# Reordering of the per-group work on TensorE, ScalarE and VectorE in the pipelined first part (GNN layer, gating, expert-weight transposes)

A Trainium2 kernel in raw Bass, reviewed for correctness before it was run.

## The reference

~~~python
import numpy as np
import jax
import jax.numpy as jnp
def _softmax(x, axis=-1):
    return jax.nn.softmax(x, axis=axis)
def _gelu(x):
    return jax.nn.gelu(x, approximate=True)
def _silu(x):
    return jax.nn.silu(x)
def _sigmoid(x):
    return jax.nn.sigmoid(x)
def _layernorm(x, axis=-1, eps=1e-05):
    m = jnp.mean(x, axis=axis, keepdims=True)
    v = jnp.var(x, axis=axis, keepdims=True)
    return (x - m) / jnp.sqrt(v + eps)
def _scatter_add(tgt, idx, src, axis=0):
    return tgt.at[idx].add(src)
def _segment_sum(src, seg, n):
    return jax.ops.segment_sum(src, seg, n)
kernel_name = 'mk_adj_ffn_d1_adj_r2_1599d5'
def setup_inputs(seed: int=0):
    np.random.seed(seed)
    _w = jnp.asarray
    def _rec_inputs():
        import jax
        import jax.numpy as jnp
        _gk = jax.random.key(seed)
        x = -0.0002928 + 1 * jax.random.normal(jax.random.fold_in(_gk, 1), (8, 1024, 128), jnp.float32)
        _a = jax.random.bernoulli(jax.random.fold_in(_gk, 2), 0.00195312, (8, 1024, 1024))
        _a = jnp.logical_or(_a, jnp.swapaxes(_a, -1, -2))
        _a = jnp.logical_or(_a, jnp.eye(1024, dtype=bool))
        _af = _a.astype(jnp.float32)
        _af = _af * jax.random.uniform(jax.random.fold_in(_gk, 3), (8, 1024, 1024), jnp.float32, 0.05, 1)
        adj = _af
        return (x, adj)
    x, adj = _rec_inputs()
    def _L0_gnn_setup():
        import jax, jax.numpy as jnp
        import numpy as np
        B, N, D, H = (8, 1024, 128, 512)
        RMS_EPS = 1e-06
        def _rmsnorm(h, w, eps=RMS_EPS):
            var = jnp.mean(jnp.square(h), axis=-1, keepdims=True)
            return h * jax.lax.rsqrt(var + eps) * w
        key = jax.random.key(seed)
        ks = jax.random.split(key, 5)
        x = jax.random.normal(ks[0], (B, N, D), dtype=jnp.float32)
        adjacency = jax.random.uniform(ks[1], (B, N, N), dtype=jnp.float32)
        epsilon = jnp.zeros((), dtype=jnp.float32)
        W1 = jax.random.normal(ks[2], (D, H), dtype=jnp.float32) * (1.0 / np.sqrt(D))
        b1 = jnp.zeros((H,), dtype=jnp.float32)
        rms_weight = jnp.ones((H,), dtype=jnp.float32)
        W2 = jax.random.normal(ks[3], (H, D), dtype=jnp.float32) * (1.0 / np.sqrt(H))
        b2 = jnp.zeros((D,), dtype=jnp.float32)
        return {'x': x, 'adjacency': adjacency, 'epsilon': epsilon, 'W1': W1, 'b1': b1, 'rms_weight': rms_weight, 'W2': W2, 'b2': b2}
    _L0_gnn_all = _L0_gnn_setup()
    _L0_gnn_in = {k: v for k, v in _L0_gnn_all.items() if k in ('epsilon', 'W1', 'b1', 'rms_weight', 'W2', 'b2')}
    del _L0_gnn_all
    def _L0_ffn_setup():
        import jax, jax.numpy as jnp
        import numpy as np
        B, S, D, H, E, K = (8, 4096, 128, 512, 8, 2)
        key = jax.random.key(seed)
        ks = jax.random.split(key, 7)
        s_in = 1.0 / np.sqrt(D)
        s_hid = 1.0 / np.sqrt(H)
        return {'x': jax.random.normal(ks[0], (B, S, D), dtype=jnp.float32), 'Wg': jax.random.uniform(ks[1], (E, D), jnp.float32, -s_in, s_in), 'bg': jax.random.uniform(ks[2], (E,), jnp.float32, -s_in, s_in), 'W1': jax.random.uniform(ks[3], (E, H, D), jnp.float32, -s_in, s_in), 'b1': jax.random.uniform(ks[4], (E, H), jnp.float32, -s_in, s_in), 'W2': jax.random.uniform(ks[5], (E, D, H), jnp.float32, -s_hid, s_hid), 'b2': jax.random.uniform(ks[6], (E, D), jnp.float32, -s_hid, s_hid)}
    _L0_ffn_all = _L0_ffn_setup()
    _L0_ffn_in = {k: v for k, v in _L0_ffn_all.items() if k in ('Wg', 'bg', 'W1', 'b1', 'W2', 'b2')}
    del _L0_ffn_all
    return {'x': x, 'adj': adj, 'L0_gnn_epsilon': _L0_gnn_in['epsilon'], 'L0_gnn_W1': _L0_gnn_in['W1'], 'L0_gnn_b1': _L0_gnn_in['b1'], 'L0_gnn_rms_weight': _L0_gnn_in['rms_weight'], 'L0_gnn_W2': _L0_gnn_in['W2'], 'L0_gnn_b2': _L0_gnn_in['b2'], 'L0_ffn_Wg': _L0_ffn_in['Wg'], 'L0_ffn_bg': _L0_ffn_in['bg'], 'L0_ffn_W1': _L0_ffn_in['W1'], 'L0_ffn_b1': _L0_ffn_in['b1'], 'L0_ffn_W2': _L0_ffn_in['W2'], 'L0_ffn_b2': _L0_ffn_in['b2']}
def reference(x, adj, L0_gnn_epsilon, L0_gnn_W1, L0_gnn_b1, L0_gnn_rms_weight, L0_gnn_W2, L0_gnn_b2, L0_ffn_Wg, L0_ffn_bg, L0_ffn_W1, L0_ffn_b1, L0_ffn_W2, L0_ffn_b2):
    import jax
    import jax.numpy as jnp
    def _L0_gnn_ref(x, adjacency, epsilon, W1, b1, rms_weight, W2, b2):
        import jax, jax.numpy as jnp
        import numpy as np
        B, N, D, H = (8, 1024, 128, 512)
        RMS_EPS = 1e-06
        def _rmsnorm(h, w, eps=RMS_EPS):
            var = jnp.mean(jnp.square(h), axis=-1, keepdims=True)
            return h * jax.lax.rsqrt(var + eps) * w
        neighbor_sum = jnp.einsum('bnm,bmd->bnd', adjacency, x)
        agg = epsilon * x + neighbor_sum
        h = jnp.einsum('bnd,dh->bnh', agg, W1) + b1
        h = jax.nn.silu(_rmsnorm(h, rms_weight))
        out = jnp.einsum('bnh,hd->bnd', h, W2) + b2
        return out
    def _L0_ffn_ref(x, Wg, bg, W1, b1, W2, b2):
        import jax, jax.numpy as jnp
        import numpy as np
        B, S, D, H, E, K = (8, 4096, 128, 512, 8, 2)
        gate_scores = jnp.einsum('bsd,ed->bse', x, Wg) + bg
        topk_scores, topk_idx = jax.lax.top_k(gate_scores, K)
        topk_probs = jax.nn.softmax(topk_scores, axis=-1)
        combine = jnp.sum(topk_probs[..., None] * jax.nn.one_hot(topk_idx, E, dtype=x.dtype), axis=-2)
        out = jnp.zeros_like(x)
        for e in range(E):
            h = jax.nn.relu(jnp.einsum('bsd,hd->bsh', x, W1[e]) + b1[e])
            y = jnp.einsum('bsh,dh->bsd', h, W2[e]) + b2[e]
            out = out + combine[..., e:e + 1] * y
        return out
    x = x + _L0_gnn_ref(_layernorm(x, axis=-1), adj, L0_gnn_epsilon, L0_gnn_W1, L0_gnn_b1, L0_gnn_rms_weight, L0_gnn_W2, L0_gnn_b2)
    x = x + _L0_ffn_ref(_layernorm(x, axis=-1), L0_ffn_Wg, L0_ffn_bg, L0_ffn_W1, L0_ffn_b1, L0_ffn_W2, L0_ffn_b2)
    return x
_drawn_inputs = setup_inputs
def setup_inputs(seed=0):
    import zlib
    import numpy as np
    out = dict(_drawn_inputs(seed))
    spreads = {'L0_gnn_b1': (0.0, 0.1), 'L0_gnn_rms_weight': (1.0, 0.2), 'L0_gnn_b2': (0.0, 0.1)}
    factors = {'L0_ffn_b1': 4.563, 'L0_ffn_b2': 3.608}
    for name, (base, spread) in spreads.items():
        noise = np.random.default_rng([zlib.crc32(name.encode()), seed]).standard_normal(out[name].shape)
        drawn = base * np.exp(spread * noise) if base else spread * noise
        out[name] = jnp.asarray(drawn.astype(out[name].dtype))
    for name, factor in factors.items():
        out[name] = (out[name] * factor).astype(out[name].dtype)
    return out
~~~

## The kernel before

This version passed the check below.

Parts that the change does not touch are left out, as marked.

~~~python
from contextlib import ExitStack
import numpy as np
import concourse.bass as bass
from concourse import mybir
FP32 = mybir.dt.float32
FP32R = mybir.dt.float32r
BF16 = mybir.dt.bfloat16
I32 = mybir.dt.int32
ALU = mybir.AluOpType
ACT = mybir.ActivationFunctionType
AX = mybir.AxisListType
P = 128
TILE = 384
def build(nc, x, adj, eps, W1, b1, rms_w, W2, b2, Wg, bg, F1, fb1, F2, fb2, out):
    B, N, D = x.shape
    H = W1.shape[1]
    E = Wg.shape[0]
    TOK = B * N
    NT = TOK // P
    TPB = N // P
    GT = 4
    GTOK = GT * P
    NG = NT // GT
    GPB = TPB // GT
    assert GPB == 2
    HC = H // P
    J = TILE // P
    NTILE = (2 * TOK + E * (TILE - 1)) // TILE
    MAXT = -(-TOK // TILE)
    R = TOK + TILE
    SPARE = NTILE - -(-2 * TOK // TILE)
    ID, GAP, CHOICE = D, D + 1, D + 2
    ROW = D + 3
    CW1, CB1, CW2, CB2 = 0, H, H + HC, H + HC + H
    WROW = CB2 + D
    BIG = 3.0e38
    slots = nc.dram_tensor("slots", [E * R + SPARE * TILE, ROW], FP32, kind="Internal").ap()
    ctx = ExitStack()
    with ctx:
        def sb(name, shape, dt=FP32):
            return ctx.enter_context(nc.sbuf_tensor(name, shape, dt))
        def sem(name):
            return ctx.enter_context(nc.semaphore(name))
# ... lines 44 to 54 left out
        siluT = sb("siluT", [P, HC, GTOK])
        rows = [sb(f"rows{i}", [P, 2, GT, ROW]) for i in range(2)]
        xn2T = sb("xn2T", [P, GTOK])
        weights = sb("weights", [P, E, WROW])
# ... lines 59 to 65 left out
        NS = HC + E * HC + E
# ... lines 67 to 133 left out
        def bank(name):
            return ctx.enter_context(nc.psum_tensor(name, [P, 512], FP32))
# ... lines 136 to 140 left out
        s_x0 = sem("x0_in")
        s_xr = sem("x_rest_in")
        s_adj = [sem(f"adj_in_sem{i}") for i in range(2)]
        s_const = sem("const_in")
# ... lines 145 to 161 left out
        s_W1l = sem("W1_lo_ready")
        s_xs = sem("x_second_in")
        s_mm = sem("adj_product_done")
        s_xn = sem("xn_ready")
        s_agg = sem("aggT_ready")
# ... lines 167 to 179 left out
        s_rs2 = sem("ln2_rstd_ready")
        s_row1 = sem("rows_first_ready")
        s_row2 = sem("rows_second_ready")
        s_xT = sem("xn2_transposed")
        s_xTc = sem("xn2T_ready")
# ... lines 185 to 194 left out
        s_dve2 = sem("dve_share_order")
        s_turn_dve = sem("dve_turns")
        s_spare = sem("spare_rows_filled")
        s_tails = sem("tails_filled")
# ... lines 199 to 221 left out
        def wait(eng, s, v):
            if not (isinstance(v, int) and v <= 0):
                eng.wait_ge(s, v)
        class Order:
# ... lines 226 to 233 left out
            def end(self):
                assert self.k <= self.links, self.k
                if self.k < self.links:
                    self.eng.sem_inc(self.s, self.links - self.k)
        def first_part(eng, step, last):
            def peeled(g):
# ... lines 240 to 242 left out
            with eng.Fori(2, B - 1) as b:
                for par in range(2):
                    step(b * 2 + par, par, b)
            for g in range(NG - 2, last + 1):
                peeled(g)
        def has(g, lag):
            return not isinstance(g, int) or 0 <= g - lag < NG
        LOOPED = (NTILE - 4) // 4
        def second_part(eng, step, lag):
# ... lines 252 to 260 left out
        def turn(t, k, n):
            return (t - k % n) // n if isinstance(t, int) else None
        block = ctx.enter_context(nc.Block())
        def fill_tails(eng, experts):
# ... lines 265 to 269 left out
        def _(sp):
# ... lines 271 to 273 left out
            sp.dma_start(adj_in[1][:, :, :], adj_g[1]).then_inc(s_adj[1], 16)
            sp.dma_start(x_all[:, TPB:2 * TPB, :], x_t[:, TPB:2 * TPB, :]).then_inc(s_xs, 16)
            sp.wait_ge(s_const, 16 * 9)
            sp.dma_start(x_all[:, 2 * TPB:NT, :], x_t[:, 2 * TPB:NT, :]).then_inc(s_xr, 16)
            def load_group(b):
                for par in range(2):
                    g = b * 2 + par
                    sp.wait_ge(s_tp, b * (2 * TPB) + (par - 1) * TPB)
                    src = adj_g[g] if isinstance(g, int) else adj_g[bass.ds(g, 1)].rearrange("o p t m -> (o p) t m")
                    sp.dma_start(adj_in[par][:, :, :], src).then_inc(s_adj[par], 16)
                    if has(g, 4):
                        store_x1(g - 4)
            def store_x1(q):
                sp.wait_ge(s_x1, q + 1)
                a, z = q * GT, (q + 1) * GT
                dst, src = ((out_t[:, a:z, :], x_all[:, a:z, :]) if isinstance(q, int) else
                            (out_t[:, bass.ds(a, GT), :], x_all[:, bass.ds(a, GT), :]))
                sp.dma_start(dst, src).then_inc(s_stored, 16)
            load_group(1)
            with sp.Fori(2, B) as b:
                load_group(b)
            sp.wait_ge(s_tp, TPB * (NG - 1))
            sp.dma_start(F1raw, F1.rearrange("e (c p) d -> p (e c) d", p=P)).then_inc(s_F1, 16)
            sp.wait_ge(s_tp, TPB * NG)
            sp.dma_start(F2raw, F2.rearrange("e d h -> d e h")).then_inc(s_F2, 16)
            for q in range(NG - 4, NG):
                store_x1(q)
            sp.wait_ge(s_table, 1)
            fill_tails(sp, range(0, E // 2))
            sp.wait_ge(s_tails, 16 * E)
            sp.wait_ge(s_spare, 16 * (SPARE + 1))
            sp.wait_ge(s_scat[0], 16 * GT * NG)
            sp.wait_ge(s_scat[1], 16 * GT * NG)
            sp.wait_ge(s_wTa, 2 * E)
            sp.wait_ge(s_fb1c, 1)
# ... lines 309 to 325 left out
        def _(pe):
            pe.wait_ge(s_ident, 1)
            def expert_weights(n):
                e = n // 2
                wait(pe, s_wTa, n - 1)
                for c in range(HC):
                    src = F2raw[:, e, c * P:(c + 1) * P] if n % 2 else F1raw[:, e * HC + c, :]
                    ins = pe.transpose(ps_t[n % 2][:, c * P:(c + 1) * P], src, ident[:, :])
                ins.then_inc(s_wT, 1)
# ... lines 335 to 346 left out
            def step(g, par, b):
                def M(m):
                    if has(g, 0):
                        if par == 0 and m % (TPB // 2) == 0:
                            pe.wait_ge(s_xl, b * 2 + m // (TPB // 2) + 1)
                        pe.wait_ge(s_lo, TPB * g + m + 1)
                        ins = three_passes(ps_agg[par][:, :], xn_hi[:, m, :], xn_lo[:, m, :],
                                           adjT_hi[m % 2][:, :], adjT_lo[m % 2][:, :],
                                           start=(m == 0), stop=(m == TPB - 1))
                        ins.then_inc(s_mm, 1)
                        if m + 2 < TPB:
                            transpose_rows(par, m + 2)
                        elif has(g, -1):
                            if m + 2 == TPB:
                                pe.wait_ge(s_epsadd, 4 * g + 8)
                            transpose_rows(1 - par, m + 2 - TPB)
                def first_layer(tiles):
                    q = g - 1
                    for j in tiles:
                        if j < 2:
                            wait(pe, s_silu, 4 * q - 1 + j)
                        else:
                            pe.wait_ge(s_hb, 4 * q + j - 1)
                        js = slice(j * P, (j + 1) * P)
                        three_passes(ps_h[j % 2][:, :], aggT_hi[:, js], aggT_lo[:, js], W1_hi[:, :], W1_lo[:, :],
                                     start=True, stop=True).then_inc(s_h, 1)
                def transpose_hidden(chunks):
                    q = g - 1
                    for c in chunks:
                        if c >= 2:
                            pe.wait_ge(s_silu, 4 * q + c - 1)
                        for j in range(GT):
                            ins = pe.transpose(ps_h[c % 2][:, j * P:(j + 1) * P],
                                               hn[:, j, c * P:(c + 1) * P], ident[:, :])
                        ins.then_inc(s_hT, 1)
                if has(g, 1):
                    pe.wait_ge(s_agg, g)
                    if isinstance(g, int) and g == 1:
                        pe.wait_ge(s_W1l, 1)
                    first_layer((0, 1))
                M(0)
                if has(g, 1):
                    first_layer((2, 3))
                M(1)
                M(2)
                if has(g, 2):
                    q = g - 2
                    pe.wait_ge(s_row1, q + 1)
                    for j in range(GT):
                        ins = pe.transpose(ps_y[:, j * P:(j + 1) * P], rows[par][:, 0, j, 0:D], ident[:, :])
                    ins.then_inc(s_xT, 1)
                if isinstance(g, int) and g == NG + 1:
                    for n in range(E, 2 * E):
                        expert_weights(n)
                M(3)
                if has(g, 2):
                    q = g - 2
                    pe.wait_ge(s_xTc, q + 1)
                    if isinstance(q, int) and q == 0:
                        pe.wait_ge(s_smallc, 1)
                    wait(pe, s_base, q)
                    for j in range(GT):
                        ins = pe.matmul(ps_g[:, j * E:(j + 1) * E], xn2T[:, j * P:(j + 1) * P], WgT,
                                        start=True, stop=True)
                    ins.then_inc(s_gate, 1)
                M(4)
                if has(g, 1):
                    pe.wait_ge(s_hn, g)
                    transpose_hidden((0, 1))
                M(5)
                if has(g, 1):
                    transpose_hidden((2, 3))
                M(6)
                M(7)
                if has(g, 2):
                    q = g - 2
                    pe.wait_ge(s_both, q + 1)
                    pe.matmul(ps_g[:, 0:(GT + 1) * E], earlier[:, :],
                              both[:, :, :].rearrange("p t e -> p (t e)"), start=True, stop=False)
                    for j in range(GT):
                        n = GT - j
                        ins = pe.matmul(ps_g[:, (j + 1) * E:(GT + 1) * E].rearrange("p (n e) -> p n e", e=E),
                                        ones[:, :], both[:, j:j + 1, :].broadcast_to([P, n, E]),
                                        start=False, stop=(j == GT - 1))
                    ins.then_inc(s_rank, 1)
                if has(g, 1):
                    q = g - 1
                    pe.wait_ge(s_silu, 4 * q + 4)
                    wait(pe, s_x1, q)
                    for j in range(GT):
                        for c in range(HC):
                            ins = pe.matmul(ps_y[:, j * P:(j + 1) * P], siluT[:, c, j * P:(j + 1) * P],
                                            W2s[:, c, :], start=(c == 0), stop=(c == HC - 1))
                    ins.then_inc(s_y, 1)
                if isinstance(g, int) and g == NG:
                    pe.wait_ge(s_F1, 16)
                    pe.wait_ge(s_F2, 16)
                    pe.wait_ge(s_lo, TPB * NG)
                    for n in range(E):
                        expert_weights(n)
                if isinstance(g, int) and g == 0:
                    pe.wait_ge(s_const, 16 * 9)
                    pe.transpose(ps_g[:, 0:NS], small[:, :], ident[0:NS, 0:NS]).then_inc(s_smallT, 1)
            first_part(pe, step, NG + 1)
            ps_e = [ps_t[0], ps_t[1]]
            ps_1 = [ps_agg[0], ps_h[0], ps_h[1], ps_agg[1]]
            ps_2 = [ps_y, ps_g]
            def tile(t, k):
                if live(t, 0):
                    pe.wait_ge(s_slot[k], 16 * (t // 4 + 1) if isinstance(t, int) else t * 4 + (16 - 4 * k))
                    wait(pe, s_eTc, t - 1)
                    for j in range(J):
                        ins = pe.transpose(ps_e[k % 2][:, j * P:(j + 1) * P], slot[k][:, j, 0:D], ident[:, :])
                    ins.then_inc(s_eT, 1)
                if live(t, 1):
                    u, ku = t - 1, (k - 1) % 4
                    pe.wait_ge(s_eTc, u + 1)
                    pe.wait_ge(s_wcur[ku],
                               16 * (u // 4 + 1) if isinstance(u, int) else u * 4 + (16 - 4 * ku))
                    for c in range(HC):
                        wait(pe, s_reluD if c % 2 else s_reluA, 2 * (u - 1) + c // 2 + 1)
                        pe.matmul(ps_1[c][:, 0:TILE], wcur[ku][:, CW1 + c * P:CW1 + (c + 1) * P],
                                  xeT[ku % 2][:, :], start=True, stop=True).then_inc(s_l1, 1)
# ... lines 470 to 482 left out
        def _(act):
# ... lines 484 to 494 left out
            def copy_weights(n):
                act.wait_ge(s_wT, n + 1)
                at = CW2 if n % 2 else CW1
                act.activation(weights[:, n // 2, at:at + H], ps_t[n % 2][:, :], ACT.Copy).then_inc(s_wTa, 1)
            def high_half(b, i):
                act.wait_ge(s_xn, b + 1)
                h = slice(i * (TPB // 2), (i + 1) * (TPB // 2))
                act.activation(xn_hi[:, h, :], xn[:, h, :], ACT.Copy).then_inc(s_xh, 1)
            def high_part(n, m):
                act.wait_ge(s_tp, n + 1)
                act.activation(adjT_hi[m % 2][:, :], ps_t[m % 2][:, :], ACT.Copy).then_inc(s_hi, 1)
            high_half(0, 0)
            high_half(0, 1)
            high_part(0, 0)
            high_part(1, 1)
            def step(g, par, b):
                def evac(m):
                    if has(g, 0 if m < TPB else -1):
                        high_part(TPB * g + m, m)
                def square(j):
                    if has(g, 1):
                        if j == 0:
                            wait(act, s_rms, g - 1)
                            wait(act, s_hT, 4 * (g - 1))
                        act.wait_ge(s_hb, 4 * (g - 1) + j + 1)
                        act.activation(hn[:, j, :], hb[:, j, :], ACT.Square,
                                       accum_out=ss[:, j:j + 1]).then_inc(s_ss, 1)
                def silu(c):
                    if has(g, 1):
                        if c == 0:
                            wait(act, s_y, g - 1)
                        act.wait_ge(s_hT, 4 * (g - 1) + c + 1)
                        act.activation(siluT[:, c, :], ps_h[c % 2][:, :], ACT.Silu,
                                       scale=rmsT[:, c:c + 1]).then_inc(s_silu, 1)
                evac(2)
                square(0)
                square(1)
                evac(3)
                square(2)
                square(3)
                evac(4)
                if has(g, 2):
                    q = g - 2
                    act.wait_ge(s_xT, q + 1)
                    wait(act, s_gate, q)
                    act.activation(xn2T[:, :], ps_y[:, :], ACT.Copy).then_inc(s_xTc, 1)
                if isinstance(g, int) and g == NG + 1:
                    for n in range(E, 2 * E):
                        copy_weights(n)
                evac(5)
                if isinstance(g, int) and g == 0:
                    act.wait_ge(s_const, 16 * 9)
                    act.activation(W1_hi[:, :], W1_raw, ACT.Copy).then_inc(s_W1h, 1)
                if isinstance(g, int) and g == 1:
                    act.wait_ge(s_smallc, 1)
                    act.activation(weights[:, :, CB1:CB1 + HC], fb1T.rearrange("p (e c) -> p e c", c=HC),
                                   ACT.Copy).then_inc(s_fb1c, 1)
                if par == 1 and has(g, -1):
                    act.wait_ge(s_mm, TPB * g + TPB // 2)
                    high_half(b + 1, 0)
                evac(6)
                silu(0)
                silu(1)
                evac(7)
                silu(2)
                silu(3)
                evac(8)
                if has(g, 2):
                    q = g - 2
                    act.wait_ge(s_row1, q + 1)
                    act.activation(rows[par][:, 1, :, 0:D], rows[par][:, 0, :, 0:D], ACT.Copy).then_inc(s_row2, 1)
                evac(9)
                if has(g, 0):
                    act.wait_ge(s_mm, TPB * g + TPB)
                    act.activation(aggT_hi[:, :], ps_agg[par][:, :], ACT.Copy).then_inc(s_aggh, 1)
                if par == 1 and has(g, -1):
                    high_half(b + 1, 1)
                if isinstance(g, int) and g == NG:
                    for n in range(E):
                        copy_weights(n)
            first_part(act, step, NG + 1)
            act.wait_ge(s_table, 1)
            fill_tails(act, range(E // 2, E))
            ps_1 = [ps_agg[0], ps_h[0], ps_h[1], ps_agg[1]]
            def tile(t, k):
                if live(t, 0):
                    act.wait_ge(s_slot[k], 16 * (t // 4 + 1) if isinstance(t, int) else t * 4 + (16 - 4 * k))
                    wait(act, s_share, t - 3)
                    act.activation(share_e[k][:, :], slot[k][:, :, GAP], ACT.Exp).then_inc(s_exp, 1)
                if live(t, 1):
                    u, ku = t - 1, (k - 1) % 4
                    for c in (0, 2):
                        act.wait_ge(s_l1, 4 * u + c + 1)
                        wait(act, s_l2, u - 1)
                        act.activation(hT[ku % 2][:, c, :], ps_1[c][:, 0:TILE], ACT.Relu,
                                       bias=wcur[ku][:, CB1 + c:CB1 + c + 1]).then_inc(s_reluA, 1)
                if live(t, 2):
                    u, ku = t - 2, (k - 2) % 4
                    act.wait_ge(s_share, u + 1)
                    act.wait_ge(s_yb, u + 1)
                    wait(act, s_ysc[ku], (u // 4) * 16 * J if isinstance(u, int) else (u - ku) * (4 * J))
                    for j in range(J):
                        ins = act.activation(ye[ku][:, j, :], yb[ku % 2][:, j, :], ACT.Copy, scale=share[ku][:, j:j + 1])
                    ins.then_inc(s_ye, 1)
            second_part(act, tile, 2)
        @block.gpsimd
        def _(pool):
            order = Order(pool, s_pool, 4)
            order.step(0)
            pool.memset(ident[:, :], 0.0)
            pool.memset(minus_half[:, :], -0.5)
            pool.memset(ln_eps[:, :], 1e-5)
# ... lines 607 to 616 left out
            for i in range(2):
                for c in range(2):
                    pool.memset(rows[i][:, c, :, CHOICE:CHOICE + 1], float(c))
            pool.iota(falling[:, :, :], [[0, GT], [-1, E]], base=E, channel_multiplier=0,
                      allow_small_or_imprecise_dtypes=True)
# ... lines 622 to 642 left out
            def x_plus_b2(b):
                xv = x_all[:, bass.ds(b * TPB, TPB), :] if not isinstance(b, int) else x_all[:, b * TPB:(b + 1) * TPB, :]
                pool.tensor_tensor(xv, xv, b2s[:, None, :].broadcast_to([P, TPB, D]), ALU.add).then_inc(s_xb, 1)
            pool.wait_ge(s_mv1, 1)
# ... lines 647 to 655 left out
            def scatter_rows(g, par, c):
                for j in range(GT):
                    pool.indirect_dma_start(
                        out=slots, out_offset=bass.IndirectOffsetOnAxis(ap=dest[1 - par][:, c, j:j + 1], axis=0),
                        in_=rows[1 - par][:, c, j, :], in_offset=None,
                        bounds_check=E * R - 1, oob_is_err=True).then_inc(s_scat[1 - par], 16)
            def step(g, par, b):
                order.step((g + 1) * 4)
                if has(g, 3):
                    pool.wait_ge(s_dest, g - 2)
                    pool.wait_ge(s_row2, g - 2)
                if has(g, 1):
                    q = g - 1
# ... lines 669 to 671 left out
                if has(g, -1):
                    add_eps(g + 1, 1 - par, b + par)
                if isinstance(g, int) and g == 0:
                    pool.wait_ge(s_const, 16 * 9)
                if par == 0 and has(g, 0):
                    pool.wait_ge(s_xn, b + 1)
                    pool.sem_inc(s_turn, 1)
                    x_plus_b2(b)
                if has(g, 3):
                    for c in range(2):
                        if not (isinstance(g, int) and g == NG + 1 and c == 0):
                            scatter_rows(g, par, c)
                if isinstance(g, int) and g == NG:
                    pool.wait_ge(s_dest, g - 1)
                    pool.wait_ge(s_row2, g - 1)
                    scatter_rows(g + 1, 1 - par, 0)
                if par == 0 and has(g, -2):
                    pool.wait_ge(s_mv1, b + 2)
                    inv_sqrt(mv1[:, :, 1], ln_eps, ve1[:, :], rstd1[:, :], TPB, s_rs1)
                if has(g, 1):
                    q = g - 1
                    pool.wait_ge(s_mv2, q + 1)
                    wait(pool, s_row1, q)
                    inv_sqrt(mv2[:, :, 1], ln_eps, ve2[:, :], rstd2[:, :], GT, s_rs2)
                order.end()
            first_part(pool, step, NG + 2)
            pool.wait_ge(s_stored, 16 * NG)
            pool.wait_ge(s_spare, 16 * (SPARE + 1))
            def add_results(t, k):
                if live(t, 2):
# ... lines 702 to 704 left out
                    prev = u - 1
                    if not (isinstance(u, int) and u == 0):
                        pool.wait_ge(s_ysc[(ku - 1) % 4],
                                     (prev // 4 + 1) * 16 * J if isinstance(u, int)
                                     else prev * (4 * J) + (4 - (ku - 1) % 4) * (4 * J))
                    pool.sem_inc(s_turn, 1)
                    for j in range(J):
                        pool.indirect_dma_start(
# ... lines 713 to 719 left out
        def _(dve):
            order = Order(dve, s_dve, 21)
            order.step(0)
            def token_tile(t):
                return x_all[:, t, :] if isinstance(t, int) else x_all[:, bass.ds(t, 1), :].rearrange("p o d -> p (o d)")
            def ln1_stats(b):
                for j in range(TPB):
                    ins = dve.bn_stats(st1[:, j, :], token_tile(b * TPB + j))
                order.link(ins)
                wait(dve, s_rs1, b)
            def ln1_aggregate(b):
                for j in range(TPB):
                    ins = dve.bn_aggr(mv1[:, j, :], st1[:, j, :])
                ins.then_inc(s_mv1, 1)
            def ln1_norm(b):
                dve.wait_ge(s_rs1, b + 1)
                for j in range(TPB):
# ... lines 737 to 739 left out
            dve.wait_ge(s_x0, 16)
            ln1_stats(0)
            ln1_aggregate(0)
            dve.wait_ge(s_made, 1)
            dve.tensor_copy(base[:, :], base0[:, :])
            dve.tensor_scalar(upto[:, :, :], upto[:, :, :], 0.0, None, ALU.is_ge)
            ln1_norm(0)
            def low_half(b, i):
                dve.wait_ge(s_xh, b * 2 + i + 1)
                h = slice(i * (TPB // 2), (i + 1) * (TPB // 2))
                dve.tensor_tensor(xn_lo[:, h, :], xn[:, h, :], xn_hi[:, h, :].bitcast(FP32),
                                  ALU.subtract).then_inc(s_xl, 1)
            def low_part(n, m):
                dve.wait_ge(s_hi, n + 1)
                dve.tensor_tensor(adjT_lo[m % 2][:, :], ps_t[m % 2][:, :], adjT_hi[m % 2][:, :].bitcast(FP32),
                                  ALU.subtract).then_inc(s_lo, 1)
            low_half(0, 0)
            low_half(0, 1)
            low_part(0, 0)
            low_part(1, 1)
            order.end()
            def step(g, par, b):
                order.step((g + 1) * 21)
                def evac(m):
                    if has(g, 0 if m < TPB else -1):
                        low_part(TPB * g + m, m)
                def add_b1(tiles):
                    if has(g, 1):
                        for j in tiles:
                            dve.wait_ge(s_h, 4 * (g - 1) + j + 1)
                            dve.tensor_tensor(hb[:, j, :], ps_h[j % 2][:, :], b1s[:, :], ALU.add).then_inc(s_hb, 1)
                def best(c, src):
                    order.link(dve.reduce_max(top[:, c, :], src[:, :, :], AX.X))
                    order.link(dve.tensor_tensor(tied[:, :, :], src[:, :, :],
                                                 top[:, c, :, None].broadcast_to([P, GT, E]), ALU.is_equal))
                    order.link(dve.tensor_tensor(tied[:, :, :], tied[:, :, :], falling[:, :, :], ALU.mult))
                    order.link(dve.reduce_max(first_of[:, c, :], tied[:, :, :], AX.X))
                    order.link(dve.tensor_tensor(onehot[:, c, :, :], falling[:, :, :],
                                                 first_of[:, c, :, None].broadcast_to([P, GT, E]), ALU.is_equal))
                add_b1((0, 1))
                evac(2)
                add_b1((2, 3))
                evac(3)
                if has(g, 2):
                    q = g - 2
                    wait(dve, s_scat[par], (q // 2) * 128 if isinstance(q, int) else (q - par) * 64)
                    ids = token_id[:, q * GT:(q + 1) * GT] if isinstance(q, int) else token_id[:, bass.ds(q * GT, GT)]
                    dve.tensor_copy(rows[par][:, :, :, ID], ids[:, None, :].broadcast_to([P, 2, GT]))
                    dve.wait_ge(s_rs2, q + 1)
                    for j in range(GT):
                        ins = dve.tensor_scalar(rows[par][:, 0, j, 0:D], token_tile(q * GT + j), mv2[:, j, 0:1],
                                                rstd2[:, j:j + 1], ALU.subtract, ALU.mult)
                    ins.then_inc(s_row1, 1)
                evac(4)
                if par == 1 and has(g, -1):
                    ln1_norm(b + 1)
                if isinstance(g, int) and g == 0:
                    dve.wait_ge(s_W1h, 1)
                    dve.tensor_tensor(W1_lo[:, :], W1_raw, W1_hi[:, :].bitcast(FP32), ALU.subtract).then_inc(s_W1l, 1)
                evac(5)
                if has(g, 1):
                    q = g - 1
                    dve.wait_ge(s_rms, q + 1)
                    wait(dve, s_hT, 4 * q)
                    for j in range(GT):
                        ins = dve.tensor_scalar(hn[:, j, :], hb[:, j, :], rms_rstd[:, j:j + 1], float(H) ** 0.5,
                                                ALU.mult, ALU.mult)
                    ins.then_inc(s_hn, 1)
                if par == 1 and has(g, -1):
                    low_half(b + 1, 0)
                evac(6)
                if has(g, 2):
                    q = g - 2
                    dve.wait_ge(s_gate, q + 1)
                    order.link(dve.tensor_tensor(score[:, :, :], ps_g[:, 0:GT * E].rearrange("p (t e) -> p t e", e=E),
                                                 bgs[:, None, :].broadcast_to([P, GT, E]), ALU.add))
                    best(0, score)
                evac(7)
                if has(g, 2):
                    order.link(dve.scalar_tensor_tensor(rest[:, :, :], onehot[:, 0, :, :], -BIG, score[:, :, :],
                                                        ALU.mult, ALU.add))
                    best(1, rest)
                    dve.tensor_tensor(both[:, 0:GT, :], onehot[:, 0, :, :], onehot[:, 1, :, :], ALU.add).then_inc(s_both, 1)
                    order.link(dve.tensor_tensor(rows[par][:, :, :, GAP], top[:, 1, None, :].broadcast_to([P, 2, GT]),
                                                 top[:, 0, None, :].broadcast_to([P, 2, GT]), ALU.subtract))
                evac(8)
                if par == 0 and has(g, -2):
                    if isinstance(b, int) and b <= 1:
                        dve.wait_ge(s_xs if b == 0 else s_xr, 16)
                    ln1_stats(b + 1)
                    dve.sem_inc(s_turn_dve, 1)
                    ln1_aggregate(b + 1)
                evac(9)
                if has(g, 0):
                    dve.wait_ge(s_aggh, g + 1)
                    dve.tensor_tensor(aggT_lo[:, :], ps_agg[par][:, :], aggT_hi[:, :].bitcast(FP32),
                                      ALU.subtract).then_inc(s_agg, 1)
                if par == 1 and has(g, -1):
                    low_half(b + 1, 1)
                if has(g, 2):
                    q = g - 2
                    dve.wait_ge(s_rank, q + 1)
                    order.link(dve.tensor_tensor(place[:, :, :], ps_g[:, 0:GT * E].rearrange("p (t e) -> p t e", e=E),
                                                 base[:, None, :].broadcast_to([P, GT, E]), ALU.add))
                    dve.tensor_tensor(base[:, :], base[:, :], ps_g[:, GT * E:(GT + 1) * E], ALU.add).then_inc(s_base, 1)
                    order.link(dve.tensor_tensor(picked[:, :, :, :], onehot[:, :, :, :],
                                                 place[:, None, :, :].broadcast_to([P, 2, GT, E]), ALU.mult))
                    wait(dve, s_scat[par], (q // 2) * 128 if isinstance(q, int) else (q - par) * 64)
                    with nc.allow_low_precision(reason="sums of whole numbers below 2**24, one of them not zero"):
                        dve.tensor_reduce(dest[par][:, :, :].rearrange("p c t -> p (c t)"),
                                          picked[:, :, :, :].rearrange("p c t e -> p (c t) e"),
                                          AX.X, ALU.add).then_inc(s_dest, 1)
                if has(g, 1):
                    q = g - 1
                    dve.wait_ge(s_y, q + 1)
                    dve.wait_ge(s_xb, b + par)
                    xv = x_all[:, q * GT:(q + 1) * GT, :] if isinstance(q, int) else x_all[:, bass.ds(q * GT, GT), :]
                    dve.tensor_tensor(xv, ps_y[:, :].rearrange("p (t d) -> p t d", d=D), xv, ALU.add).then_inc(s_x1, 1)
                    dve.wait_ge(s_x1, g)
                    dve.sem_inc(s_turn_dve, 1)
                if isinstance(g, int) and g == 0:
                    dve.wait_ge(s_smallT, 1)
                    dve.tensor_copy(smallT[:, :], ps_g[:, 0:NS]).then_inc(s_smallc, 1)
                if has(g, 1):
                    q = g - 1
                    for j in range(GT):
                        ins = dve.bn_stats(st2[:, j, :], token_tile(q * GT + j))
                    order.link(ins)
                    dve.sem_inc(s_turn_dve, 1)
                    for j in range(GT):
                        ins = dve.bn_aggr(mv2[:, j, :], st2[:, j, :])
                    ins.then_inc(s_mv2, 1)
                order.end()
            first_part(dve, step, NG + 1)
            order.step((NG + 3) * 21)
            dve.wait_ge(s_base, NG)
            dve.tensor_copy(tail[:, :], base[0:1, :])
            order.link(dve.tensor_tensor(t_cnt[:, :], base[0:1, :], base0[0:1, :], ALU.subtract))
            order.link(dve.tensor_tensor(t_gt[:, :, :], t_cnt[:, :, None].broadcast_to([1, E, MAXT]), step_k[:, :, :], ALU.is_gt))
            order.link(dve.tensor_reduce(t_nt[:, :], t_gt[:, :, :], AX.X, ALU.add))
            order.link(dve.tensor_tensor(t_m[:, :, :], t_nt[:, None, :].broadcast_to([1, E, E]), upto[:, :, :], ALU.mult))
            order.link(dve.tensor_reduce(t_end[:, :], t_m[:, :, :], AX.X, ALU.add))
            order.link(dve.tensor_tensor(t_ge[:, :, :], t_idx[:, :, :], t_end[:, None, :].broadcast_to([1, NTILE, E]), ALU.is_ge))
            order.link(dve.tensor_tensor(t_gn[:, :, :], t_ge[:, :, :], t_nt[:, None, :].broadcast_to([1, NTILE, E]), ALU.mult))
            dve.tensor_reduce(t_e[:, :], t_ge[:, :, :], AX.X, ALU.add)
            order.link(dve.tensor_reduce(t_s[:, :], t_gn[:, :, :], AX.X, ALU.add))
            order.link(dve.tensor_tensor(t_o[:, :], t_idx[:, :, 0], t_s[:, :], ALU.subtract))
# ... lines 887 to 894 left out
            def tile(t, k):
                if live(t, 0):
                    dve.wait_ge(s_eT, t + 1)
                    wait(dve, s_ysc[k], (t // 4) * 16 * J if isinstance(t, int) else (t - k) * (4 * J))
                    dve.tensor_copy(goes[k][:, :], slot[k][:, :, ID]).then_inc(s_goes, 1)
                    wait(dve, s_l1, 4 * (t - 1))
# ... lines 901 to 925 left out
_INS = ["x", "adj", "L0_gnn_epsilon", "L0_gnn_W1", "L0_gnn_b1", "L0_gnn_rms_weight", "L0_gnn_W2", "L0_gnn_b2",
        "L0_ffn_Wg", "L0_ffn_bg", "L0_ffn_W1", "L0_ffn_b1", "L0_ffn_W2", "L0_ffn_b2"]
def kernel(**inputs):
# ... lines 929 to 932 left out
    for name in _INS:
# ... lines 934 to 937 left out
        args.append(nc.dram_tensor(f"in_{name}", a.shape, mybir.dt.from_np(a.dtype), kind="ExternalInput").ap())
    shape = inputs["x"].shape
    tokens = shape[0] * shape[1]
    args.append(nc.dram_tensor("out_0", (tokens + TILE, shape[2]), FP32, kind="ExternalOutput").ap())
# ... lines 942 to 945 left out
~~~

## The change

The change reschedules one step of the software pipeline so that the adjacency product on TensorE is held up less by side work. The row transposes, the gate product and the hidden transposes each move one `M(m)` later. ScalarE and VectorE issue more of their `evac` work back to back. The first layer-norm of the next batch, its high and low halves and the second row copy go to the end of the step, off the path that feeds the adjacency matmuls.

~~~diff
--- before.py
+++ after.py
@@ -388,18 +388,19 @@
                 if has(g, 1):
                     first_layer((2, 3))
                 M(1)
                 M(2)
+                if isinstance(g, int) and g == NG + 1:
+                    for n in range(E, 2 * E):
+                        expert_weights(n)
+                M(3)
                 if has(g, 2):
                     q = g - 2
                     pe.wait_ge(s_row1, q + 1)
                     for j in range(GT):
                         ins = pe.transpose(ps_y[:, j * P:(j + 1) * P], rows[par][:, 0, j, 0:D], ident[:, :])
                     ins.then_inc(s_xT, 1)
-                if isinstance(g, int) and g == NG + 1:
-                    for n in range(E, 2 * E):
-                        expert_weights(n)
-                M(3)
+                M(4)
                 if has(g, 2):
                     q = g - 2
                     pe.wait_ge(s_xTc, q + 1)
                     if isinstance(q, int) and q == 0:
@@ -408,16 +409,15 @@
                     for j in range(GT):
                         ins = pe.matmul(ps_g[:, j * E:(j + 1) * E], xn2T[:, j * P:(j + 1) * P], WgT,
                                         start=True, stop=True)
                     ins.then_inc(s_gate, 1)
-                M(4)
+                M(5)
                 if has(g, 1):
                     pe.wait_ge(s_hn, g)
                     transpose_hidden((0, 1))
-                M(5)
+                M(6)
                 if has(g, 1):
                     transpose_hidden((2, 3))
-                M(6)
                 M(7)
                 if has(g, 2):
                     q = g - 2
                     pe.wait_ge(s_both, q + 1)
@@ -525,51 +525,49 @@
                             wait(act, s_y, g - 1)
                         act.wait_ge(s_hT, 4 * (g - 1) + c + 1)
                         act.activation(siluT[:, c, :], ps_h[c % 2][:, :], ACT.Silu,
                                        scale=rmsT[:, c:c + 1]).then_inc(s_silu, 1)
+                square(0)
                 evac(2)
-                square(0)
                 square(1)
-                evac(3)
                 square(2)
                 square(3)
+                evac(3)
                 evac(4)
+                evac(5)
                 if has(g, 2):
                     q = g - 2
                     act.wait_ge(s_xT, q + 1)
                     wait(act, s_gate, q)
                     act.activation(xn2T[:, :], ps_y[:, :], ACT.Copy).then_inc(s_xTc, 1)
                 if isinstance(g, int) and g == NG + 1:
                     for n in range(E, 2 * E):
                         copy_weights(n)
-                evac(5)
                 if isinstance(g, int) and g == 0:
                     act.wait_ge(s_const, 16 * 9)
                     act.activation(W1_hi[:, :], W1_raw, ACT.Copy).then_inc(s_W1h, 1)
                 if isinstance(g, int) and g == 1:
                     act.wait_ge(s_smallc, 1)
                     act.activation(weights[:, :, CB1:CB1 + HC], fb1T.rearrange("p (e c) -> p e c", c=HC),
                                    ACT.Copy).then_inc(s_fb1c, 1)
-                if par == 1 and has(g, -1):
-                    act.wait_ge(s_mm, TPB * g + TPB // 2)
-                    high_half(b + 1, 0)
                 evac(6)
+                evac(7)
                 silu(0)
                 silu(1)
-                evac(7)
+                evac(8)
                 silu(2)
                 silu(3)
-                evac(8)
-                if has(g, 2):
-                    q = g - 2
-                    act.wait_ge(s_row1, q + 1)
-                    act.activation(rows[par][:, 1, :, 0:D], rows[par][:, 0, :, 0:D], ACT.Copy).then_inc(s_row2, 1)
                 evac(9)
                 if has(g, 0):
                     act.wait_ge(s_mm, TPB * g + TPB)
                     act.activation(aggT_hi[:, :], ps_agg[par][:, :], ACT.Copy).then_inc(s_aggh, 1)
                 if par == 1 and has(g, -1):
+                    high_half(b + 1, 0)
                     high_half(b + 1, 1)
+                if has(g, 2):
+                    q = g - 2
+                    act.wait_ge(s_row1, q + 1)
+                    act.activation(rows[par][:, 1, :, 0:D], rows[par][:, 0, :, 0:D], ACT.Copy).then_inc(s_row2, 1)
                 if isinstance(g, int) and g == NG:
                     for n in range(E):
                         copy_weights(n)
             first_part(act, step, NG + 1)
@@ -790,10 +788,8 @@
                         ins = dve.tensor_scalar(rows[par][:, 0, j, 0:D], token_tile(q * GT + j), mv2[:, j, 0:1],
                                                 rstd2[:, j:j + 1], ALU.subtract, ALU.mult)
                     ins.then_inc(s_row1, 1)
                 evac(4)
-                if par == 1 and has(g, -1):
-                    ln1_norm(b + 1)
                 if isinstance(g, int) and g == 0:
                     dve.wait_ge(s_W1h, 1)
                     dve.tensor_tensor(W1_lo[:, :], W1_raw, W1_hi[:, :].bitcast(FP32), ALU.subtract).then_inc(s_W1l, 1)
                 evac(5)
@@ -804,10 +800,8 @@
                     for j in range(GT):
                         ins = dve.tensor_scalar(hn[:, j, :], hb[:, j, :], rms_rstd[:, j:j + 1], float(H) ** 0.5,
                                                 ALU.mult, ALU.mult)
                     ins.then_inc(s_hn, 1)
-                if par == 1 and has(g, -1):
-                    low_half(b + 1, 0)
                 evac(6)
                 if has(g, 2):
                     q = g - 2
                     dve.wait_ge(s_gate, q + 1)
@@ -822,21 +816,15 @@
                     dve.tensor_tensor(both[:, 0:GT, :], onehot[:, 0, :, :], onehot[:, 1, :, :], ALU.add).then_inc(s_both, 1)
                     order.link(dve.tensor_tensor(rows[par][:, :, :, GAP], top[:, 1, None, :].broadcast_to([P, 2, GT]),
                                                  top[:, 0, None, :].broadcast_to([P, 2, GT]), ALU.subtract))
                 evac(8)
-                if par == 0 and has(g, -2):
-                    if isinstance(b, int) and b <= 1:
-                        dve.wait_ge(s_xs if b == 0 else s_xr, 16)
-                    ln1_stats(b + 1)
-                    dve.sem_inc(s_turn_dve, 1)
-                    ln1_aggregate(b + 1)
                 evac(9)
                 if has(g, 0):
                     dve.wait_ge(s_aggh, g + 1)
                     dve.tensor_tensor(aggT_lo[:, :], ps_agg[par][:, :], aggT_hi[:, :].bitcast(FP32),
                                       ALU.subtract).then_inc(s_agg, 1)
                 if par == 1 and has(g, -1):
-                    low_half(b + 1, 1)
+                    ln1_norm(b + 1)
                 if has(g, 2):
                     q = g - 2
                     dve.wait_ge(s_rank, q + 1)
                     order.link(dve.tensor_tensor(place[:, :, :], ps_g[:, 0:GT * E].rearrange("p (t e) -> p t e", e=E),
@@ -848,8 +836,17 @@
                     with nc.allow_low_precision(reason="sums of whole numbers below 2**24, one of them not zero"):
                         dve.tensor_reduce(dest[par][:, :, :].rearrange("p c t -> p (c t)"),
                                           picked[:, :, :, :].rearrange("p c t e -> p (c t) e"),
                                           AX.X, ALU.add).then_inc(s_dest, 1)
+                if par == 0 and has(g, -2):
+                    if isinstance(b, int) and b <= 1:
+                        dve.wait_ge(s_xs if b == 0 else s_xr, 16)
+                    ln1_stats(b + 1)
+                    dve.sem_inc(s_turn_dve, 1)
+                    ln1_aggregate(b + 1)
+                if par == 1 and has(g, -1):
+                    low_half(b + 1, 0)
+                    low_half(b + 1, 1)
                 if has(g, 1):
                     q = g - 1
                     dve.wait_ge(s_y, q + 1)
                     dve.wait_ge(s_xb, b + par)
~~~

## The check

The check is the build for the chip, then a run in the instruction-level simulator with its race detector on. The run must end, and the outputs must be finite and agree with the reference within bounds. The ways it can end:

A. it passes
B. a data race: two accesses to the same memory (SBUF, PSUM or DRAM) that nothing orders, a PSUM bank conflict among them
C. a semaphore race: a wait that different increments can meet, or an increment or clear that is not ordered with a wait and can change what the wait sees
D. deadlock or hang: instructions wait on each other for ever, whether the build finds the cycle, the simulator stops, or the run times out
E. NaN or inf turns up in an output or on the way
F. wrong values: finite, but they differ from the reference by more than the check allows
G. a read of memory that was never written or still holds another tile's data, or an access out of bounds
H. the build refuses the kernel: no space, an operand or instruction that the hardware rules do not allow, or a check of the builder such as low-precision accumulation
I. the chip stops the program with an error

## The review, before the run

Sizes: B=8, TPB=8, GT=4, NG=16, E=8. Steps run to g = NG+1 = 17 on PE, ACT and DVE.

**Adjacency tiles (`ps_t`, `adjT_hi`, `adjT_lo`).** `M(m)` waits `s_lo` at TPB*g+m+1, then transposes tile m+2 into the bank just freed. `high_part` waits `s_tp` n+1, which follows the matmul that last read that half. ACT now runs `evac(3)`, `evac(4)`, `evac(5)` before the `xn2T` copy. Their transposes follow `M(1)`, `M(2)`, `M(3)`, all ahead of the PE row transposes. Safe.

**Squares.** `square(0)` before `evac(2)` needs `s_hb` from `add_b1(0)`, which needs only PE's `first_layer((0, 1))` at the top of the step. `square(2)` needs `add_b1(2)`, behind DVE `evac(2)`, behind ACT `evac(2)`, which is issued earlier. Safe. `hn` and `ss` reuse is still guarded by `s_hT` and `s_rms`.

**Hidden transposes and SiLU.** ACT `evac(7)` needs the transposes after `M(5)`, which come before `transpose_hidden((0, 1))`. `transpose_hidden((2, 3))` needs `silu(0)` and `silu(1)`, which follow `evac(7)`. `M(7)` needs `evac(7)`, not `evac(8)`. No cycle.

**`xn`, `xn_hi`, `xn_lo`.** The dropped wait `s_mm` at TPB*g+TPB//2 is covered by the stronger `act.wait_ge(s_mm, TPB * g + TPB)` ahead of both `high_half` calls. `ln1_norm(b + 1)` follows the `s_aggh` wait, and `low_half` waits `s_xh`. The later `ln1_stats` still feeds Pool's `s_mv1` wait one step before `ln1_norm` needs `s_rs1`. Safe.

**Rows.** The second copy still waits `s_row1`. Pool's scatter still waits `s_row2`, and DVE's rewrite still waits `s_scat`. At g=NG the copy precedes `copy_weights`, so Pool's early wait on `s_row2` NG-1 is met.

**`ps_y`, `ps_g`.** Row transposes wait `s_row1`, which DVE issues after its `s_x1` wait. The gate product waits `s_xTc` and `s_base`. Safe.

**Expert weights at g = NG+1.** This is the place that deserves the least trust. PE now runs all of `for n in range(E, 2 * E): expert_weights(n)` before the row transposes that end in `ins.then_inc(s_xT, 1)`. ACT keeps the other order: it first does `act.wait_ge(s_xT, q + 1)` with q=15, so 16, and only then `copy_weights(n)` for n = 8..15.

Counts: `s_wTa` rises only in `copy_weights`. ACT's step NG runs it for n = 0..7, so `s_wTa` is 8. `s_xT` has been raised for groups 0..14, so it is 15.

- PE n=8: `wait(pe, s_wTa, n - 1)` asks for 7 and passes.
- PE n=9: asks for 8 and passes.
- PE n=10: asks for 9. That needs `copy_weights(8)`.
- ACT stands at `s_xT >= 16`, before `copy_weights(8)`. The sixteenth increment is in PE's stream after `expert_weights(15)`.

Each engine waits for something that the other issues later. The two `ps_t` banks let PE run only two `expert_weights` calls ahead, and eight are queued. The Trainium skill's architecture page says each engine has its own instruction stream and that streams synchronize only through semaphores, so nothing else can break this. g is a Python integer here, `has(17, 2)` holds, and the `M` calls are empty at this step, so nothing intervenes. The old code raised `s_xT` before the weight loop, matching ACT.

DVE then sticks at `s_gate` 16 and SP at `s_wTa` 2*E. The second part never starts.

No race was found in the earlier steps that would be reported sooner. `Order` links keep their number per step, and shapes, dtypes and numerics are unchanged.

Chances: A 2%, B 2%, C 1%, D 93%, E 0.5%, F 0.5%, G 0.5%, H 0.5%, I 0%.

Forecast: D

## The result

The version deadlocked.

~~~text
DeadlockException: Deadlock detected!
simulate(): machine quiescent with 52 timeline(s) still parked — deadlock:
  core 0 I-138: parked on SemWait { wait: SyncWait { sync_type: semaphore, id: 160, ant_name: Some("table_ready"), wait_mode: sem_ge_imm, wait_value: Some(1), wait_reg: None }, receive_overhead_ns: 0 }
  core 0 I-1804: parked on DeviceAcquire { device: Engine { engine: PE, component: WAIT_STAGE }, role: OTHER, parts: DeviceParts { mask: 65535, mode: 0 } }
  core 0 I-1804: parked on SemWait { wait: SyncWait { sync_type: semaphore, id: 162, ant_name: Some("weights_copied_act"), wait_mode: sem_ge_imm, wait_value: Some(9), wait_reg: None }, receive_overhead_ns: 29 }
  core 0 I-1805: parked on DeviceAcquire { device: Engine { engine: PE, component: WAIT_STAGE }, role: OTHER, parts: DeviceParts { mask: 65535, mode: 0 } }
  core 0 I-1806: parked on DeviceAcquire { device: Engine { engine: PE, component: WAIT_STAGE }, role: OTHER, parts: DeviceParts { mask: 65535, mode: 0 } }
  core 0 I-1807: parked on DeviceAcquire { device: Engine { engine: PE, component: WAIT_STAGE }, role: OTHER, parts: DeviceParts { mask: 65535, mode: 0 } }
  core 0 I-1809: parked on DeviceAcquire { device: Engine { engine: PE, component: WAIT_STAGE }, role: OTHER, parts: DeviceParts { mask: 65535, mode: 0 } }
  core 0 I-1810: parked on DeviceAcquire { device: Engine { engine: PE, component: WAIT_STAGE }, role: OTHER, parts: DeviceParts { mask: 65535, mode: 0 } }
  core 0 I-1811: parked on DeviceAcquire { device: Engine { engine: PE, component: WAIT_STAGE }, role: OTHER, parts: DeviceParts { mask: 65535, mode: 0 } }
  core 0 I-1812: parked on DeviceAcquire { device: Engine { engine: PE, component: WAIT_STAGE }, role: OTHER, parts: DeviceParts { mask: 65535, mode: 0 } }
  core 0 I-1822: parked on DeviceAcquire { device: Engine { engine: PE, component: WAIT_STAGE }, role: OTHER, parts: DeviceParts { mas
~~~

## The repair

A later version passed the same check. Against the failing version:

~~~diff
--- before.py
+++ after.py
@@ -383,28 +383,28 @@
                     pe.wait_ge(s_agg, g)
                     if isinstance(g, int) and g == 1:
                         pe.wait_ge(s_W1l, 1)
                     first_layer((0, 1))
                 M(0)
                 if has(g, 1):
                     first_layer((2, 3))
                 M(1)
                 M(2)
-                if isinstance(g, int) and g == NG + 1:
-                    for n in range(E, 2 * E):
-                        expert_weights(n)
                 M(3)
                 if has(g, 2):
                     q = g - 2
                     pe.wait_ge(s_row1, q + 1)
                     for j in range(GT):
                         ins = pe.transpose(ps_y[:, j * P:(j + 1) * P], rows[par][:, 0, j, 0:D], ident[:, :])
                     ins.then_inc(s_xT, 1)
+                if isinstance(g, int) and g == NG + 1:
+                    for n in range(E, 2 * E):
+                        expert_weights(n)
                 M(4)
                 if has(g, 2):
                     q = g - 2
                     pe.wait_ge(s_xTc, q + 1)
                     if isinstance(q, int) and q == 0:
                         pe.wait_ge(s_smallc, 1)
                     wait(pe, s_base, q)
                     for j in range(GT):
                         ins = pe.matmul(ps_g[:, j * E:(j + 1) * E], xn2T[:, j * P:(j + 1) * P], WgT,
~~~

## Which parts matter

Each of these was run through the same check:

- only the part of the repair at lines 392 to 394 (from `if isinstance(g, int) and g == NG + 1:`) of the failing version: deadlocked, as before
- only the part of the repair at lines 402 to 402 (from `M(4)`) of the failing version: deadlocked, as before

## Why

**The lines.** The change moved this block in PE's `step` ahead of the row transposes:

`if isinstance(g, int) and g == NG + 1:`
`for n in range(E, 2 * E):`
`expert_weights(n)`

The row transposes end in `ins.then_inc(s_xT, 1)`. ACT's order was kept: `act.wait_ge(s_xT, q + 1)` first, then `copy_weights(n)` for n = 8 to 15.

**Code order in step g = NG+1 = 17.** `has(17, 0)` and `has(17, 1)` are false, so PE's `M` calls, first layer and hidden transposes are empty. `has(17, 2)` holds with q = 15.

- PE: `expert_weights(8)` to `expert_weights(15)`, then the row transposes that raise `s_xT`.
- ACT: the wait on `s_xT`, then `copy_weights(8)` to `copy_weights(15)`, each raising `s_wTa`.

**The counts.** In step NG, ACT ran `copy_weights` for n = 0 to 7, so `s_wTa` can reach 8. `s_xT` was raised once for each of groups 0 to 14, so it is 15, and ACT asks for 16. PE runs `wait(pe, s_wTa, n - 1)`: n = 8 asks for 7, n = 9 asks for 8, n = 10 asks for 9.

The ninth increment is in `copy_weights(8)`, behind ACT's wait. The sixteenth `s_xT` increment is behind `expert_weights(15)`, in PE's stream. Each engine waits for work that stands later in the other's stream.

**The message.** I-1804 is parked on "weights_copied_act" with `wait_value: Some(9)`, which fits `s_wTa` at n = 10. The PE instructions that the list prints after it are parked on `WAIT_STAGE`. The wait on "table_ready" for 1 fits `sp.wait_ge(s_table, 1)`. DVE must pass `s_gate` 16 and then `s_base` 16 before its table code, and the gate product is behind PE's stall.

**The repair.** It is one move in two parts: the block leaves its place after `M(2)` and returns after `ins.then_inc(s_xT, 1)`, before `M(4)`. PE then raises `s_xT` to 16, ACT passes its wait, and the `expert_weights` and `copy_weights` calls alternate two deep. This cures the cycle; it does not silence a check.

**The parts.** Neither half is enough.

- With only the removal, `expert_weights(8)` to `expert_weights(15)` are issued nowhere, so `s_wT` stays at 8 and `copy_weights(8)` waits for 9. By the code this is a different deadlock from the first.
- With only the insertion, the early loop is still there and stops at n = 10 as before.

The moved `M` calls, `evac` calls, squares, layer-norm blocks and second row copy are untouched by the repair, and the repaired version passes with them. They have nothing to do with the fault.

**Not settled.** The printed list is cut off, so ACT's wait on `s_xT` does not appear in it and comes from the code. The lines that name `s_wTa` and `s_table` are left out, as is the line that raises `s_table`. The messages of the two partial runs are not shown.

## On a chip

The same hang would occur on a chip: the cycle is in the order of waits and increments in two instruction streams, not in a rule of the checker. The Trainium skill's "Debugging Trainium Hangs" page lists an unsatisfiable set of semaphore waits as a cause of hangs, and such a run ends in an execution timeout; no chip run is shown.

## The review in hindsight

The review was right. The deciding step was to compare PE's and ACT's order in the peeled step NG+1 instead of checking each wait alone: "PE n=10: asks for 9. That needs `copy_weights(8)`." It counted `s_wTa` at 8 and `s_xT` at 15, and the value 9 is the one in the tool's message.

It has a flaw. It said SP sticks "at `s_wTa` 2*E". In the code `sp.wait_ge(s_table, 1)` comes before `sp.wait_ge(s_wTa, 2 * E)`, and the table needs DVE past `s_base` 16, so SP stops earlier. The parked wait on "table_ready" agrees with that. The slip does not touch the cycle or the forecast.

## What to carry to other kernels

When work is moved within one engine's stream, write down the order of the same exchanges on the partner engine and check that both still agree. Count how far a producer can run ahead on its buffers: here two banks allowed two `expert_weights` calls (four transposes each) before the first copy had to happen, and eight calls were queued ahead of the increment that the copier needed. Check the peeled first and last steps separately, since in this kernel the blocks guarded by a fixed step number run only there.
